# A change to a kernel

A Trainium2 kernel in Tile. Each change is traced through the code before it is run; then its result is given, and at the end why.

## The inputs

The reference program's inputs, by name, type and shape:

~~~text
x: float32 [4, 256, 256]
itok_BxS_13_99985: int32 [4, 256]
ctx_2048: float32 [4, 256, 256]
itok_BxS_0_1023: int32 [4, 256]
mask_BxSx4224_bf0: bool [4, 256, 528]
L0_ffn_gate_w: float32 [256, 768]
L0_ffn_up_w: float32 [256, 768]
L0_ffn_down_w: float32 [768, 256]
L0_ffn_gate_scale: float32 [768]
L0_ffn_up_scale: float32 [768]
L0_ffn_down_scale: float32 [256]
L1_ffn_w1: float32 [704, 256]
L1_ffn_w2: float32 [256, 704]
L1_ffn_w3: float32 [704, 256]
L2_xattn_wq: float32 [256, 256]
L2_xattn_wk: float32 [256, 256]
L2_xattn_wv: float32 [256, 256]
L2_xattn_wo: float32 [256, 256]
L2_ffn_gate_w: float32 [1024, 256]
L2_ffn_gate_b: float32 [1024]
L2_ffn_val_w: float32 [1024, 256]
L2_ffn_val_b: float32 [1024]
L2_ffn_out_w: float32 [256, 1024]
L2_ffn_out_b: float32 [256]
L3_xattn_W_kvc: float32 [256, 64]
L3_xattn_W_dq: float32 [256, 96]
L3_xattn_W_uq: float32 [96, 2048]
L3_xattn_W_qr: float32 [96, 1024]
L3_xattn_W_uk: float32 [64, 2048]
L3_xattn_W_kr: float32 [64, 64]
L3_xattn_W_uv: float32 [64, 2048]
L3_xattn_W_o: float32 [2048, 256]
L3_ffn_gate_w: float32 [256, 64]
L3_ffn_gate_proj_w: float32 [64, 256, 96]
L3_ffn_up_proj_w: float32 [64, 256, 96]
L3_ffn_down_proj_w: float32 [64, 96, 256]
~~~

## The kernel

This version passes the check below. Parts that the changes do not touch are left out, as marked.

~~~python
from contextlib import ExitStack
from functools import partial
import numpy as np
import concourse.bacc as bacc
import concourse.bass as bass
import concourse.tile as tile
from concourse import mybir
from concourse._compat import with_exitstack
from concourse.bass_utils import run_bass_kernel_spmd
from concourse.masks import make_identity
F32 = mybir.dt.float32
BF16 = mybir.dt.bfloat16
I32 = mybir.dt.int32
AF = mybir.ActivationFunctionType
ALU = mybir.AluOpType
AX = mybir.AxisListType
P = 128
B, S, D = 4, 256, 256
NTOK = B * S
NT = NTOK // P
CH = 512
NCH = NTOK // CH
TPC = CH // P
LN_EPS = 1e-5
QEPS = 1e-5
ROUND = 1.5 * 2.0**23
# ... lines 27 to 32 left out
NEG = 1e30
E3, I3, K3 = 64, 96, 8
ORDERED = {mybir.EngineType.PE, mybir.EngineType.DVE, mybir.EngineType.Activation,
           mybir.EngineType.Pool}
GROUP, WEIGHTS, FIRST = 4, 6, 2
AHEAD, ROW_HOMES = 7, 9
BOUND = (48, 48, 56, 58, 60, E3, E3, E3)
LOADS = ((0, 1), (2,), (3,), (4,), (5,), (6, 7))
EARLY_ADDS = 4
CAP = 192
HALF = P // 2
RPP = 2 * CAP // P
NROWS = E3 * CAP
NPAIR = NTOK * K3
NSTAGE = 9
HX = (0, 4, 5)
KEPT = (1, 3, 5)
DEEP = (7, 2, 6, 8)
HW = D + 1
def chunks_of(n):
    return [(i, min(P, n - i)) for i in range(0, n, P)]
PE, DVE, ACT, POOL, SP = "PE", "DVE", "ACT", "POOL", "SP"
REACH = 0.06
LAST, GAP = {PE: 0.12, ACT: 0.09, DVE: 0.05}, {POOL: 0.04}
NA2, NA4 = 18, 6
LANES = (3, 2)
LATER = 20.0
PULL, SKEW = 0.00368, 28.0
DUE = dict(x0=0.0, f0=50.0, x1=70.0, f1=100.0, x2=140.0, f2=190.0, q3=140.0, h3=260.0, t3=240.0)
DUE_WEIGHTS = dict(fp8=80.0, f1=170.0, p2=330.0, f2=160.0, win=250.0, kv=240.0, p3=200.0)
class Buf:
    def __init__(self, ap=None, role=None, slot=None, ready=None):
        self.ap, self.role, self.slot, self.ready, self.used = ap, role, slot, ready, 0.0
    def __getitem__(self, key):
        return self.ap[key]
class Op:
    def __init__(self, engine, us, reads=(), writes=(), new=(), func=None, kb=0):
        self.engine, self.us, self.reads, self.writes = engine, us, reads, writes
        self.new, self.func, self.kb = new, func, kb
class Join:
    def __init__(self, threads):
        self.threads = threads
class Thread:
    def __init__(self, gen, due):
        self.gen, self.due, self.done, self.request = gen, due, False, None
class Flow:
    def __init__(self):
        self.free = dict.fromkeys((PE, DVE, ACT, POOL, SP), 0.0)
        self.func, self.dma = None, 0.0
        self.roles, self.makers, self.threads, self.parts = {}, {}, [], {}
    def role(self, name, n, make=None):
        self.roles[name], self.makers[name] = [0.0] * n, make
    def part(self, name, role, ks):
        self.parts[name] = role, ks
    def slots(self, name):
        role, ks = self.parts.get(name, (name, None))
        times = self.roles[role]
        return [(times[k], k) for k in (range(len(times)) if ks is None else ks) if times[k] is not None]
    def go(self, gen, due=0.0):
        th = Thread(gen, due)
        self.threads.append(th)
        self.resume(th, None)
        return th
    def resume(self, th, value):
        try:
            th.request = th.gen.send(value)
            while isinstance(th.request, float):
                th.due, th.request = th.request, th.gen.send(None)
        except StopIteration:
            th.done = True
            self.threads.remove(th)
    def release(self, *bufs):
        for b in bufs:
            self.roles[b.role][b.slot] = max(b.used, b.ready or 0.0)
# ... lines 107 to 123 left out
    def take(self, spec):
        name, args = spec[0], spec[1:]
        k = min(self.slots(name))[1]
        name = self.parts.get(name, (name,))[0]
        self.roles[name][k] = None
        make = self.makers[name]
        return Buf(make(k, *args) if make else None, name, k)
    def run(self):
        while self.threads:
# ... lines 133 to 148 left out
            else:
# ... lines 150 to 160 left out
                if op.engine:
                    self.free[op.engine] = end + GAP.get(op.engine, 0.0)
                    whole += REACH + LAST.get(op.engine, 0.0)
                if op.kb:
                    self.dma = max(self.dma, end) + op.kb / 250.0
                    whole = self.dma + 2.0
                got = [self.take(spec) for spec in op.new]
                for b in op.reads:
                    b.used = max(b.used, whole)
                for b in list(op.writes) + got:
                    b.used, b.ready = max(b.used, whole), whole
                self.resume(th, got[0] if len(got) == 1 else got)
    @property
    def now(self):
        return max(self.free.values())
@with_exitstack
def model(ctx: ExitStack, tc: tile.TileContext, a: dict, out: bass.AP):
    nc = tc.nc
    PSUM = bass.MemoryType.PSUM
    const = ctx.enter_context(tc.tile_pool(name="const", bufs=1))
    small = ctx.enter_context(tc.tile_pool(name="small", bufs=6))
    dram = ctx.enter_context(tc.tile_pool(name="dram", bufs=1, space=bass.MemoryType.DRAM))
    before_experts = ExitStack()
    early = ctx.enter_context(tc.tile_pool(name="early", bufs=1))
    stage = before_experts.enter_context(tc.tile_pool(name="stage", bufs=1))
    acts = before_experts.enter_context(tc.tile_pool(name="acts", bufs=1))
    banks = before_experts.enter_context(tc.tile_pool(name="banks", bufs=1, space=PSUM))
    def scal(n, name):
        return small.tile([P, n], F32, tag=f"s{n}", name=name)
    def held(pool, shape, name, dtype=F32):
        return pool.tile(shape, dtype, tag=name, name=name)
    xb = [held(const, [P, 2, D], f"x{b}") for b in range(B)]
    def x_t(t):
        return xb[t // 2][:, t % 2, :]
    ident = held(const, [P, P], "ident")
    make_identity(nc, ident)
    identb = held(const, [P, P], "identb", BF16)
    nc.vector.tensor_copy(identb, ident)
    ones = held(const, [P, P], "ones")
    nc.gpsimd.memset(ones, 1.0)
    mhalf = held(const, [P, 1], "mhalf")
    nc.gpsimd.memset(mhalf, -0.5)
    rnd = held(const, [P, 2], "rnd")
    nc.gpsimd.memset(rnd[:, 0:1], ROUND)
    nc.gpsimd.memset(rnd[:, 1:2], -ROUND)
    order_of = held(const, [P, max(NT * E3, 2 * HW)], "order")
    nc.gpsimd.memset(order_of, 0.0)
    order = order_of[:, : NT * E3].rearrange("p (t e) -> p t e", t=NT)
    blank, blank_row = order_of[:, :HW], order_of[:, HW : 2 * HW]
    nc.gpsimd.memset(blank_row[:, D : D + 1].bitcast(I32), NPAIR)
    hs = dram.tile([NROWS, HW], F32, tag="hs", name="hs")
    yd = dram.tile([NPAIR, D], F32, tag="yd", name="yd")
    ctxT = held(early, [P, 2, NTOK], "ctxT")
    cx = held(early, [P, NT, D], "cx")
    ids = held(const, [P, 2 * NT], "ids", I32)
    idf = held(const, [P, 2 * NT], "idf")
    emask = held(early, [P, E0, NT], "emask")
    sc0 = held(early, [P, 12], "sc0")
    dsc0 = held(early, [P, D], "dsc0")
    b2o = held(early, [P, D], "b2o")
    q1_both = held(early, [P, 2, 2 * I1], "q1", BF16)
    q1 = [q1_both[:, k, :] for k in range(2)]
    q12 = held(early, [P, 2 * RPP * HW], "q12", BF16)
    q2 = [held(early, [P, 2 * I2], f"q2{k}", BF16) for k in range(3)]
    means = held(early, [P, 8], "means")
    wmask = held(early, [P, NT, S], "wmask", BF16)
    deep = held(early, [P, len(DEEP) * K3 * HW], "deep")
    kvc = held(const, [P, NT, KVC3], "kvc")
    kpos = held(early, [P, S], "kpos")
    mid = held(early, [P, NT], "mid")
    lower, upper = slice(0, KVC3), slice(KVC3, P)
# ... lines 232 to 238 left out
    wrot3 = held(const, [QC3, H3 * R3], "wrot3")
    gate3 = held(const, [P, 2, E3], "gate3")
    tri = held(const, [P, P], "tri", BF16)
    nc.gpsimd.memset(tri, 1.0)
# ... lines 243 to 247 left out
    nc.gpsimd.memset(onesb, 1.0)
    first_i = held(const, [P, E3], "first_i", I32)
    nc.gpsimd.iota(first_i, pattern=[[-CAP, E3]], base=NROWS, channel_multiplier=0)
    first = held(const, [P, E3], "first")
    nc.vector.tensor_copy(first, first_i)
    sel = held(const, [P, NT, E3], "sel", BF16)
    lgs = q1_both.rearrange("p k i -> p (k i)")[:, 2 * RPP * HW : 2 * RPP * HW + 2 * NT * E3]
    lgs = lgs.bitcast(F32).rearrange("p (t e) -> p t e", t=NT)
    tops = held(const, [P, NT, 2 * K3], "tops")
    rstds = held(const, [P, NT], "rstds")
    slots = held(const, [P, NT, K3], "slots", I32)
    over = held(const, [P, NT], "over")
    bound = held(const, [P, K3], "bound")
    for j in range(K3):
        nc.gpsimd.memset(bound[:, j : j + 1], float(NROWS - BOUND[j] * CAP))
    choice_w = held(const, [P, NT, K3], "choice_w")
    tick = held(const, [1, 1], "tick")
    nc.sync.dma_start(ids, a["ids"])
    for b in range(2):
        nc.sync.dma_start(xb[b], a["x"][b].rearrange("(h p) d -> p h d", p=P))
        for e in (2 * b, 2 * b + 1):
            cols = slice(e * S, (e + 1) * S)
# ... lines 270 to 283 left out
    ps = banks.tile([P, 2, NT], F32, tag="bank0", name="ps_far")
# ... lines 285 to 287 left out
    far_i = small.tile([P, 1], I32, tag="far_i", name="far_i", bufs=1)
# ... lines 289 to 306 left out
    def expert_parts(gu, dn):
        return (
            gu.rearrange("p (e c i) -> p e c i", e=GROUP, c=2), dn.rearrange("p (e d) -> p e d", e=GROUP)
        )
    def expert_sources(k):
        es = slice(k * GROUP, (k + 1) * GROUP)
        return a["w3_gu"][:, es, :, :], a["w3_dn"][:, es, :]
# ... lines 314 to 321 left out
    def home_parts(wt):
        return expert_parts(wt[:, : GROUP * 4 * I3], wt[:I3, GROUP * 4 * I3 :])
    def fetch(k, parts):
        for dst, source in zip(parts, expert_sources(k)):
            nc.sync.dma_start(dst, source)
    readers = []
    puts = [[] for _ in range(K3)]
    def needs(ld, group, wanted, reason):
        for w in wanted:
            tc.add_manual_dep(
                ld.ins, w.name,
                mybir.DependencyInfo(mybir.DependencyClass.Sync, mybir.DependencyReason.DATA),
                reason=reason,
            )
        tc.declare_no_dep(ld.ins, group=group, keep=wanted + readers, reason=reason)
        tc.add_to_no_dep_group(group, ld.ins)
        readers.append(ld.ins)
    hbs = {
        p: v[:, : 2 * RPP * HW].bitcast(F32).rearrange("p (j d) -> p j d", j=RPP)
        for p, v in enumerate(
            (q2[2], q1_both.rearrange("p k i -> p (k i)"), q12, wmask.rearrange("p t s -> p (t s)"))
        )
    }
    in_early = len(hbs)
    def fill_rows(p, since):
        ld = nc.sync.dma_start(
            hbs[p], hs[2 * p * CAP : 2 * (p + 1) * CAP, :].rearrange("(j p) d -> p j d", p=P)
        )
        wanted = [i for n, js in zip(since, puts[: 2 * p + 2]) for i in js[n:]]
        needs(ld, "put", wanted, "rows of these choices alone")
        tc.add_to_no_dep_group("rows", ld.ins)
    def layers(nk):
        flow = Flow()
        go, release = flow.go, flow.release
        def due(b, stage):
            return DUE[stage] + SKEW * b
        def maker(pool, tag):
            return lambda k, shape, name, dtype=F32: pool.tile(
                shape, dtype, tag=f"{tag}{k}", name=name
            )
        def stage_tile(k, name):
            if k in DEEP:
                o = DEEP.index(k) * K3 * HW
                return deep[:, o : o + K3 * HW]
            return stage.tile([P, K3 * HW], F32, tag=f"stg{k}", name=name)
# ... lines 367 to 378 left out
        def bank(shape, name):
            return ("bank", shape, name)
        def a2(shape, name, dtype=F32):
            return ("a2", shape, name, dtype)
        def a4(shape, name):
            return ("a4", shape, name)
        def sc(name):
            return ("sc", [P, 16], name)
        X = [Buf(ready=3.0 + t) for t in range(NT)]
        CT = [Buf(ready=5.0 + b) for b in range(B)]
# ... lines 389 to 398 left out
        WIN = [Buf() for _ in range(NT)]
        SEL = [Buf() for _ in range(NT)]
        def chunked(t, c):
            return t.rearrange("p (c i) -> p c i", c=c)
        def parts_of(name, c):
            return a[name].rearrange("(c p) i -> p c i", p=P)
        def loader():
            def fill(name, b):
                l = loads[name]
                l.ap, l.role, l.slot, l.ready, l.used = b.ap, b.role, b.slot, b.ready, b.used
            def put(buf, queue, kb, *pairs):
                engine = SP if queue is nc.sync else ACT
                yield Op(engine, 0.06 * len(pairs), (), (buf,), kb=kb)
                for dst, source in pairs:
                    queue.dma_start(dst, source)
            def stage_in(name, kb, pairs):
                b = yield Op(SP, 0.06, new=[("wq3" if name == "wq3" else "stg", name)], kb=kb)
                for dst, source in pairs(b.ap):
                    nc.sync.dma_start(dst, source)
                fill(name, b)
            def simple(name, c):
                return lambda t: [(chunked(t[:, : c * a[name].shape[1]], c), parts_of(name, c))]
# ... lines 421 to 533 left out
        def fp8_weights():
            for o in range(0, 2 * I0, CH):
                for k in range(2):
                    yield from fp8_piece(loads[("w0_gate", "w0_up")[k]], FP8[k][o // CH], o, CH)
            for o in range(0, 6 * D, CH):
                yield from fp8_piece(loads["w0_down"], FP8[2][o // CH], o, CH)
# ... lines 540 to 577 left out
        def halves(q):
            def parts(t):
                n = q.shape[1] // 2
                return [(t[:, k * n : (k + 1) * n], q[:, k * n : (k + 1) * n]) for k in range(2)]
            return parts
        def parts12(t):
            p = I1 - 5 * P
            return [(t[:, : 5 * D], q12[:, : 5 * D]), (t[:p, 5 * D : 6 * D], q12[:p, 5 * D : 6 * D])]
        Q1 = [Buf(), Buf(), Buf()]
        Q2 = [Buf(), Buf(), Buf()]
        def ffn1_weights():
            yield from ternary(halves(q1[0]), loads["w1_1"], I1 * D, 0, Q1[0])
            yield from ternary(halves(q1[1]), loads["w1_3"], I1 * D, 1, Q1[1])
            yield from ternary(parts12, loads["w1_2"], I1 * D, 2, Q1[2])
        def ffn2_weights():
            for k, name in enumerate(("w2_gate", "w2_val", "w2_out")):
                yield from ternary(halves(q2[k]), loads[name], I2 * D, 3 + k, Q2[k])
        def scaled_context():
            for b in range(B):
                yield Op(POOL, 1.6, (CX,), (CX4[b],))
                v = cx[:, 2 * b : 2 * b + 2, :]
                nc.gpsimd.tensor_scalar(v, v, DH1**-0.5, None, ALU.mult)
        def product(dst, done, lhs, rhs, scale, reads):
            ps = yield Op(PE, 1.72, reads, new=[bank([P, 2, S], "ps_p2")])
            for c in range(2):
                for k in range(2):
                    nc.tensor.matmul(
                        ps.ap[:, c, :], lhs[:, k, c * P : (c + 1) * P], rhs[:, k, :],
                        start=k == 0, stop=k == 1,
                    )
            yield Op(ACT, 0.51, (ps,), (done,))
            nc.scalar.activation(dst, ps.ap, AF.Copy, scale=scale)
            release(ps)
        def w2(k):
            w = loads["w2_all"].ap[:, 2 * k * D : 2 * (k + 1) * D]
            return w.rearrange("p (c e) -> p c e", c=2)
        def mvo_of(k):
            return loads["mvo"].ap[:, k * 2 * S : (k + 1) * 2 * S].rearrange("p (c e) -> p c e", c=2)
        def products2():
            yield Op(None, 0.0, (loads["mvo"], loads["w2_all"]))
            for k, scale in ((0, D**-0.5), (1, 1.0)):
                yield from product(
                    mvo_of(k), MVO, w2(2 * k), w2(2 * k + 1), scale, (loads["w2_all"],)
                )
        def context2(b):
            gc = yield Op(None, 0.0, (loads["w2_all"],), new=[a4([P, 2, 2, S], "gc2")])
            keys = ctxT[:, :, b * S : (b + 1) * S]
            reads, done = (loads["w2_all"], CT[b]), Buf()
            yield from product(gc[:, 0], done, w2(0), keys, D**-0.5, reads)
            yield from product(gc[:, 1], done, keys, w2(3), 1.0, reads)
            g = GC2[b]
            g.ap, g.role, g.slot, g.ready, g.used = gc.ap, gc.role, gc.slot, done.ready, done.used
        def centred_gate():
            ps = yield Op(PE, 0.4, (GATE3,), new=[bank([P, E3], "ps_gm")])
            for dc in range(2):
                nc.tensor.matmul(ps.ap, ones, gate3[:, dc, :], start=dc == 0, stop=dc == 1)
            yield Op(DVE, 0.5, (ps,), (GATE3C,))
            for dc in range(2):
                nc.vector.scalar_tensor_tensor(
                    gate3[:, dc, :], ps.ap, -1.0 / D, gate3[:, dc, :], ALU.mult, ALU.add
                )
            release(ps)
        def windows():
            for t in range(NT):
                d = yield Op(POOL, 1.0, new=[a2([P, S], "d")])
                nc.gpsimd.tensor_scalar(d.ap, kpos, mid[:, t : t + 1], None, ALU.subtract)
                yield Op(POOL, 0.63, (d,), (d,))
                nc.gpsimd.tensor_mul(d.ap, d.ap, d.ap)
                yield Op(POOL, 1.05, (d,), (WIN[t],))
                nc.gpsimd.tensor_scalar(
                    wmask[:, t, :], d.ap, LOOKBACK**2 / 4.0, -NEG, ALU.is_gt, ALU.mult
                )
                release(d)
        def latent_steps(dst, ps, done):
            yield Op(ACT, 0.68, (ps,), (done,))
            nc.scalar.copy(dst[lower, 0], ps.ap[lower])
            nc.scalar.copy(dst[upper, 1], ps.ap[upper])
        def products3():
# ... lines 656 to 659 left out
            W = Buf()
# ... lines 661 to 693 left out
        def keys_values():
            yield Op(None, 0.0, (loads["keys3"],))
            keys3 = loads["keys3"].ap[:, : 2 * NTOK].rearrange("p (i s) -> p i s", i=2)
            for b in range(B):
                cols = slice(b * S, (b + 1) * S)
                K = Buf()
# ... lines 700 to 751 left out
        def norm_turned(b, dst, o):
            h = yield Op(None, 0.0, new=[a2([P, 2, D], "h")])
            yield from norms((2 * b, 2 * b + 1), h)
            ps = yield Op(PE, 0.5, (h,), new=[bank([P, 2, S], "tp_h")])
            for k in range(2):
                for dc in range(2):
                    nc.tensor.transpose(
                        ps.ap[:, dc, k * P : (k + 1) * P], h[:, k, dc * P : (dc + 1) * P], ident
                    )
            yield Op(ACT, 0.51, (ps,), (dst,))
            nc.scalar.copy(dst[:, :, o : o + S], ps.ap)
            release(h, ps)
        def add_to_x(t, y, ps):
            yield Op(DVE, 0.39, (ps,), (X[t],))
            nc.vector.tensor_add(x_t(t), y, x_t(t))
        def ctx_rows(dc, b, o, n):
            return ctxT[:, dc, b * S + o : b * S + o + n]
# ... lines 769 to 799 left out
        def turned(h, dst, o):
            ps = yield Op(PE, 0.5, (h,), new=[bank([P, 2, S], "tp_h")])
            for k in range(2):
                for dc in range(2):
                    nc.tensor.transpose(
                        ps.ap[:, dc, k * P : (k + 1) * P], h[:, k, dc * P : (dc + 1) * P], ident
                    )
            yield Op(ACT, 0.51, (ps,), (dst,))
            nc.scalar.copy(dst[:, :, o : o + S], ps.ap)
            release(ps)
        def few_normed(b, hT):
            h = yield Op(None, 0.0, new=[a2([P, 2, D], "h")])
            yield from norms((2 * b, 2 * b + 1), h)
            n = few_h[b]
            n.ap, n.role, n.slot, n.ready, n.used = h.ap, h.role, h.slot, h.ready, h.used
            yield from turned(n, hT, b % 2 * S)
# ... lines 816 to 903 left out
        def chunk_turned(c, at):
            hT = yield Op(None, 0.0, new=[a4([P, 2, CH], "hT")])
            yield Join([go(norm_turned(2 * c + k, hT, k * S), at) for k in range(2)])
            return hT
# ... lines 908 to 954 left out
        def last_use(key, *names):
            uses[key] -= 1
            if not uses[key]:
                for name in names:
                    loads[name].used = max(loads[name].used, flow.now)
                    release(loads[name])
# ... lines 961 to 1146 left out
        def first_experts():
            yield Join([keys_thread])
            for parts, k in first_weights:
                yield Op(SP, 0.12, (), (CX, *CT, *Q2), kb=1152)
                fetch(k, parts)
        def more_experts():
            for k, home in enumerate(homes):
                taken = [f"deep{n}" for n in (DEEP[:1], DEEP[2:3], DEEP[3:])[k]]
                yield Op(SP, 0.12, (ASKED,), new=[(n, "wt") for n in taken], kb=1152)
                fetch(FIRST + k, home_parts(home))
        waiting = [2] * B
        ASKED = Buf()
        before = [len(js) for js in puts]
        PUT = [Buf() for _ in range(K3)]
        def first_rows():
            for p in range(in_early - 1):
                yield Op(SP, 0.06, PUT[2 * p : 2 * p + 2], kb=386)
                fill_rows(p, before)
        def token_tile(t):
            b = t // 2
            at = due(b, "x1") + 5.0 * (t % 2)
            yield at
            yield from attention1(t, at)
            if t % 2 == 0:
                go(context2(b), due(b, "x2") - 10.0)
            yield due(b, "f1") + 5.0 * (t % 2)
            yield from ffn1(t)
            waiting[b] -= 1
            if not waiting[b]:
                go(batch(b), due(b, "x2"))
# ... lines 1177 to 1329 left out
        def qv(q):
            return q.ap[:, : H3 // 2 * S].rearrange("p (h s) -> p h s", h=H3 // 2)
        def softmax3(t, first, q, es, at):
            n, b = 4 // nk, t // 2
            keys3 = loads["keys3"].ap[:, : 2 * NTOK].rearrange("p (i s) -> p i s", i=2)
# ... lines 1335 to 1397 left out
        def tile3(t, q, lane, left):
# ... lines 1399 to 1450 left out
            release(lps, w)
        def normed_rows(t, hx, rows, row_data):
            yield Op(POOL, 0.2, (), (hx,))
            nc.gpsimd.iota(
# ... lines 1455 to 1473 left out
            hx.ready = hx.used = row_data[1].ready
        def scatter(t, hx, rows, row_data, places, at):
            for j in range(K3):
                yield at + LATER * j
# ... lines 1478 to 1491 left out
        def attention3(b):
            lane = yield Op(None, 0.0, new=[("lane3",)])
            q = yield Op(None, 0.0, new=[("stg", "q0"), ("stg", "q1")])
            yield from queries3(b, q)
            if b == B - 1:
                ASKED.ready = flow.now
            left = [2]
            for k in range(2):
                go(tile3(2 * b + k, q, lane, left), due(b, "h3") + 15.0 * k)
        with tc.manual_schedule(engines=ORDERED | {mybir.EngineType.SP}):
            go(loader())
            if nk == 1:
# ... lines 1504 to 1525 left out
    psum = ctx.enter_context(tc.tile_pool(name="psum", bufs=2, space=PSUM))
    def ps_mm(shape, name):
        return psum.tile(shape, F32, tag="mm", name=name, bufs=2)
    def ps_tp(shape, name, dtype=F32):
        return psum.tile(shape, dtype, tag="tp", name=name, bufs=1)
    def ps_acc(shape, name):
        return psum.tile(shape, F32, tag="acc", name=name, bufs=2)
    def layernorm(t, pool, bufs):
        st = small.tile([P, 6], F32, tag="bst", name="bst")
        nc.vector.bn_stats(st, x_t(t))
        mv = scal(2, "mv")
        nc.vector.bn_aggr(mv, st)
        rstd = scal(1, "rstd")
        nc.vector.tensor_scalar(rstd, mv[:, 1:2], LN_EPS, None, ALU.add)
        nc.gpsimd.tensor_tensor(rstd, rstd, mhalf, ALU.pow)
        h = pool.tile([P, D], F32, tag="h", name="h", bufs=bufs)
        nc.vector.tensor_scalar(h, x_t(t), mv[:, 0:1], rstd, ALU.subtract, ALU.mult)
        return h
    def add_to_x(t, y):
        nc.vector.tensor_add(x_t(t), y, x_t(t))
    moe = ctx.enter_context(tc.tile_pool(name="moe", bufs=2, reuse_waits="tile"))
    def moe_tile(shape, tag, bufs):
        return moe.tile(shape, F32, tag=tag, name=tag, bufs=bufs)
    diag = moe_tile([P, NT // 2, K3, P], "diag", 1)
    homes += [moe_tile([P, n_wt], f"wt{k}", 1) for k in range(len(homes), WEIGHTS)]
    row_homes = [moe_tile([P, RPP, HW], f"hb{k}", 1) for k in range(ROW_HOMES)]
    weights = [parts for parts, _ in first_weights]
    weights += [home_parts(homes[k % WEIGHTS]) for k in range(E3 // GROUP - FIRST)]
    def load_rows(p):
        if p not in hbs:
            hbs[p] = row_homes[p % ROW_HOMES]
        fill_rows(p, [0] * K3)
    late = held(const, [P, NT, K3], "late")
    part, kept, tot = (held(const, [P, NT], n) for n in ("part", "kept", "tot"))
    left, by_tile = scal(1, "left"), scal(NT, "by_tile")
    left_i = small.tile([P, 1], I32, tag="left_i", name="left_i", bufs=1)
    def wide(v):
        return v.unsqueeze(2).to_broadcast([P, NT, E3])
    with tc.manual_schedule(engines=ORDERED):
        nc.vector.tensor_tensor(
            late, tops[:, :, K3:], bound.unsqueeze(1).to_broadcast([P, NT, K3]), ALU.is_le
        )
        nc.vector.tensor_reduce(over, late, AX.X, ALU.max)
        ps = ps_acc([P, NT], "ps_over")
        nc.tensor.matmul(ps, ones, over, start=True, stop=True)
        nc.scalar.activation(by_tile, ps, AF.Copy, accum_out=left)
        nc.scalar.copy(left_i, left)
        nc.vector.tensor_sub(lgs, lgs, wide(tops[:, :, 0]))
        nc.vector.tensor_mul(lgs, lgs, wide(rstds))
        nc.scalar.activation(lgs, lgs, AF.Exp)
        nc.vector.tensor_mul(lgs, lgs, sel)
        nc.vector.tensor_reduce(tot, lgs, AX.X, ALU.add)
        nc.vector.reciprocal(tot, tot)
        nc.vector.tensor_mul(part, tot, over)
        nc.vector.tensor_sub(kept, tot, part)
    rv = nc.values_load(left_i[0:1, 0:1], min_val=0, max_val=NTOK)
    with tc.If(rv > 0):
        rwo = held(moe, [P, NT, E3], "rwo")
        nc.vector.tensor_mul(rwo, lgs, wide(part))
        spare = diag.rearrange("p t j q -> p (t j q)")
        hTs = [
            spare[:, c * 2 * CH : (c + 1) * 2 * CH].rearrange("p (k s) -> p k s", k=2)
            for c in range(NCH)
        ]
        for t in range(NT):
            h = layernorm(t, moe, 1)
            tp = ps_tp([P, 2, P], "tp_h")
            for dc in range(2):
                nc.tensor.transpose(tp[:, dc, :], h[:, dc * P : (dc + 1) * P], ident)
            nc.scalar.copy(hTs[t // TPC][:, :, t % TPC * P : (t % TPC + 1) * P], tp)
        with tc.For_i(0, E3, 1) as e:
            dn = moe_tile([I3, D], "dn_left", 1)
            nc.sync.dma_start(dn, a["w3_dn"][:, bass.ds(e, 1), :].rearrange("p e d -> p (e d)"))
            gu = moe_tile([P, 4 * I3], "gu_left", 1)
            nc.sync.dma_start(gu, a["w3_gu"][:, bass.ds(e, 1), :, :].rearrange("p e k i -> p (e k i)"))
            for c in range(NCH):
                pg, pu = ps_mm([I3, CH], "ps_g3"), ps_mm([I3, CH], "ps_u3")
                for ps, o in ((pg, 0), (pu[HALF:], I3), (pu[:HALF], P)):
                    for dc in range(2):
# ... lines 1605 to 1607 left out
                        )
                g = moe_tile([I3, CH], "g_left", 1)
                nc.scalar.activation(g, pg, AF.Silu)
                nc.vector.tensor_mul(g, pu, g)
                for k in range(TPC):
                    t = c * TPC + k
                    y = ps_acc([P, D], "ps_y")
                    nc.tensor.matmul(y, g[:, k * P : (k + 1) * P], dn, start=True, stop=True)
                    w = scal(1, "w_left")
                    nc.vector.tensor_copy(w, rwo[:, t, bass.ds(e, 1)])
                    nc.vector.scalar_tensor_tensor(x_t(t), y, w, x_t(t), ALU.mult, ALU.add)
    silu = small.tile([P, 1], F32, tag="silu", name="silu", bufs=1)
    eqs = moe_tile([P, K3, E3], "eqs", 1)
    backs, gats = [], {}
    late_rows = [q.bitcast(F32)[:, : NT // 2 * D] for q in (*q2, wmask.rearrange("p t s -> p (t s)"))]
    free_homes = [homes[k % WEIGHTS] for k in range(E3 // GROUP - FIRST, E3 // GROUP - FIRST + 4)]
    n_pairs = E3 // 2
    def choice_weights(t):
        top = tops[:, t, K3:].unsqueeze(2).to_broadcast([P, K3, E3])
        every = lambda v: v[:, t, :].unsqueeze(1).to_broadcast([P, K3, E3])
        nc.vector.tensor_tensor(eqs, every(order), top, ALU.is_equal)
        nc.vector.tensor_mul(eqs, eqs, every(lgs))
        nc.vector.tensor_reduce(choice_w[:, t, :], eqs, AX.X, ALU.add)
    tp_rows = ps_tp([P, 2, CH], "tp_hb")
    hbTs, acts, gs = (
        [moe_tile(shape, f"{name}{k}", 1) for k in range(2)]
        for name, shape in (
            ("hbT", [P, 2, RPP * P]), ("act", [I3, 2, CAP]), ("g4", [I3, 2, CAP])
        )
    )
    def rows_turned(p):
        hb, hbT = hbs[p], hbTs[p % 2]
        tp, turns = tp_rows, []
        for dc in range(2):
            for j in range(RPP):
                turned = nc.tensor.transpose(
                    tp[:, dc, j * P : (j + 1) * P], hb[:, j, dc * P : (dc + 1) * P], ident
                )
                tc.declare_no_dep(turned.ins, group="turned", reason="its copy is waited for")
                turns.append(turned.ins)
        for turn in turns:
            tc.add_to_no_dep_group("turned", turn)
        if p:
            copied = nc.scalar.copy(hbT, tp[:, :, : RPP * P])
            tc.declare_no_dep(copied.ins, group="rows turned", reason="its use is waited for")
            tc.add_to_no_dep_group("rows turned", copied.ins)
        else:
            nc.scalar.copy(hbT[:, 0], tp[:, 0, : RPP * P])
            nc.vector.tensor_copy(hbT[:, 1], tp[:, 1, : RPP * P])
        return hbT, turned
    def load_results(js, p):
        half = NT // 2
        for h in range(2):
            if js[0] in (0, 2, 3) and (h == 0 or js[0] == 0):
                g = free_homes.pop(0)[:, : NT * D]
            elif js[0] in (4, 5):
                g = late_rows[2 * (js[0] - 4) + h]
            elif js[0] == 6:
                g = (cx.rearrange("p t d -> p (t d)"), ctxT.rearrange("p c r -> p (c r)"))[h]
            else:
                continue
            g = g.rearrange("p (t j d) -> p t j d", j=len(js), d=D)
            n = 2 if js[0] == 6 else g.shape[1]
            for j in js:
                gats.setdefault(j, []).append(g)
            for t0 in range(0, g.shape[1], n):
                at = (h * half + t0) * P * K3
                source = yd[at : at + n * P * K3, :].rearrange("(t p j) d -> p t j d", p=P, j=K3)
                ld = nc.sync.dma_start(
                    g[:, t0 : t0 + n].rearrange("p t j d -> p t (j d)"),
                    source[:, :, js[0] : js[-1] + 1, :].rearrange("p t j d -> p t (j d)"),
                )
                needs(ld, "back", backs[: RPP * (p + 1)], "results of these choices alone")
    def result(t, j):
        gs = gats[j]
        n = NT // len(gs)
        return gs[t // n][:, t % n, j - min(js for js in LOADS if j in js)[0], :]
    def add_result(t, j):
        return nc.vector.scalar_tensor_tensor(
            x_t(t), result(t, j), choice_w[:, t, j : j + 1], x_t(t), ALU.mult, ALU.add
        )
    def sum_result(y, t, j):
        nc.tensor.matmul(
            y, diag[:, t // 2, j, :], result(t, j), start=j == 0, stop=j == K3 - 1
        )
    loaded = {}
    for js in LOADS:
        last = max(min(BOUND[j] - 1, E3 - K3 + j) // 2 for j in js)
        loaded[last] = js
    on_pe = [(t, j) for j in range(K3) for t in range(0, NT, 2)]
    on_dve = [(t, j) for j in range(K3) for t in range(1, NT, 2)]
    added_at = {n_pairs - 1 - EARLY_ADDS + k: tj for k, tj in enumerate(on_dve[:EARLY_ADDS])}
    lower, upper = slice(0, HALF), slice(HALF, P)
    mine = (slice(0, CAP), slice(CAP, 2 * CAP))
    whole = (slice(0, P), slice(HALF, CAP))
    rest = (slice(P, CAP), slice(0, HALF))
    def known(later, earlier):
        tc.add_manual_dep(
            later.ins, earlier.ins.name,
            mybir.DependencyInfo(mybir.DependencyClass.Sync, mybir.DependencyReason.DATA),
            reason="waited for where a wait is free",
        )
    products = {}
    def product_made(p, *muls):
        for mul in products.pop(p - 2, ()):
            tc.add_to_no_dep_group("products", mul.ins)
        for mul in muls:
            tc.declare_no_dep(mul.ins, group="products", reason="its use is waited for")
            tc.add_to_no_dep_group("gated", mul.ins)
        products.setdefault(p, []).extend(muls)
    def upper_sums(p, hbT, gu, g, act):
        ps = ps_mm([P, CAP], "ps_u3")
        for dc in range(2):
            for i, c in enumerate((lower, upper)):
# ... lines 1722 to 1725 left out
        for i, c in enumerate((lower, upper)):
            ready = nc.vector.tensor_mul(act[:HALF, i], ps[c], g[:HALF, i])
            made.append(ready)
        product_made(p, *made)
        return ready
    def main_sums(act, dn):
        y = ps_acc([P, 4, D], "ps_y")
        for i in range(2):
            nc.tensor.matmul(y[:, 2 * i], act[:, i, whole[i]], dn[:, i], start=True, stop=True)
        return y
    def rest_sums(y, act, dn):
        for i, c in enumerate((lower, upper)):
            mm = nc.tensor.matmul(y[c, 1], act[:, i, rest[i]], dn[:, i], start=True, stop=True)
        return mm
    def put_results(p, yb):
        for j in (0, 2, 1):
            put = nc.gpsimd.indirect_dma_start(
                out=yd[:, :],
                out_offset=bass.IndirectOffsetOnAxis(
                    ap=hbs[p][:, j, D : D + 1].bitcast(I32), axis=0
                ),
                in_=yb[:, j, :], in_offset=None, bounds_check=NPAIR - 1, oob_is_err=False,
            )
            tc.declare_no_dep(put.ins, group="back", reason="distinct rows")
            tc.add_to_no_dep_group("back", put.ins)
            backs.append(put.ins)
    def beside(p):
        if p < 2 * NT and p % 2 == 0:
            choice_weights(p // 2)
        n, m = len(on_pe), n_pairs - 2 * NT
        for t, j in on_pe[max(p - 2 * NT, 0) * n // m : max(p - 2 * NT + 1, 0) * n // m]:
            nc.vector.tensor_scalar(
                diag[:, t // 2, j, :], ident, choice_w[:, t, j : j + 1], None, ALU.mult
            )
        for q in range(p + AHEAD if p else AHEAD - 1, min(p + AHEAD + 1, n_pairs)):
            load_rows(q)
        if p in fetched:
            fetch(fetched[p], weights[fetched[p]])
        if p in loaded:
            load_results(loaded[p], p)
        if p in added_at:
            add_result(*added_at[p])
    early_groups = FIRST + len(DEEP) - 1
    fetched = {round(2.2 * k): early_groups + k for k in range(E3 // GROUP - early_groups)}
    def experts():
        for p in range(in_early - 1, AHEAD - 1):
            load_rows(p)
        nc.scalar.activation(silu, mhalf, AF.Silu)
        nc.vector.tensor_mul(lgs, lgs, wide(kept))
        hbT, turned = rows_turned(0)
        before = ready = None
        for p in range(n_pairs + 1):
            if p < n_pairs:
                e = 2 * p % GROUP
                gu, dn = (v[:, e : e + 2] for v in weights[2 * p // GROUP])
                ps = ps_mm([P, 2, CAP], "ps_gu")
                for i in range(2):
                    for dc in range(2):
                        nc.tensor.matmul(
                            ps[:, i], gu[:, i, dc, :P], hbT[:, dc, mine[i]], start=dc == 0, stop=dc == 1
                        )
                g = gs[p % 2]
                gated = nc.scalar.activation(g, ps[:I3], AF.Silu)
                tc.declare_no_dep(gated.ins, group="gated", reason="ordered through the sums before")
                tc.add_to_no_dep_group("gated", gated.ins)
                own = hbT
                act = acts[p % 2]
                if p == 0:
                    ready = upper_sums(p, own, gu, g, act)
                turned = None
                if p + 1 < n_pairs:
                    hbT, turned = rows_turned(p + 1)
                    if p > 0:
                        known(turned, ready)
                half = nc.vector.tensor_mul(act[HALF:], ps[I3:], g[HALF:])
                product_made(p, half)
            if p > 0:
                yb = hbs[p - 1][:, :, :D]
                y = main_sums(*before)
                if p < n_pairs:
                    ready = upper_sums(p, own, gu, g, act)
                else:
                    nc.scalar.copy(yb[:, ::2, :], y[:, :RPP:2])
                mm = rest_sums(y, *before)
                if p < n_pairs:
                    known(mm, half)
                    copied = nc.scalar.copy(yb, y[:, :RPP])
                    for group in ("back", "rows", "results"):
                        tc.declare_no_dep(copied.ins, group=group, reason="ordered through the rows' use")
                    tc.add_to_no_dep_group("results", copied.ins)
                else:
                    nc.scalar.copy(yb[:, 1, :], y[:, 1])
                put_results(p - 1, yb)
                beside(p - 1)
            if p < n_pairs:
                before = act, dn
    def sums():
        def store(t):
            nc.scalar.dma_start(out[t // 2, t % 2 * P : (t % 2 + 1) * P, :], x_t(t))
        ys = {t: (ps_mm if t < NT // 2 else ps_acc)([P, D], "ps_sum") for t in range(0, NT, 2)}
        put_out = nc.gpsimd.memset(tick, 0.0)
        for j in range(K3 - 2):
            for t in range(0, NT, 2):
                sum_result(ys[t], t, j)
        for t, j in on_dve[EARLY_ADDS : -NT]:
            add = add_result(t, j)
            tc.add_manual_dep(
                add.ins, put_out.ins.name,
                mybir.DependencyInfo(mybir.DependencyClass.Sync, mybir.DependencyReason.DATA),
                reason="the last results are on their way",
            )
        for t in range(0, NT, 2):
            for j in range(K3 - 2, K3):
                sum_result(ys[t], t, j)
                add_result(t + 1, j)
            store(t + 1)
            add_to_x(t, ys[t])
            store(t)
    with tc.manual_schedule(engines=ORDERED | {mybir.EngineType.SP}):
        experts()
        sums()
def rope_tables():
    half = R3 // 2
    inv = (1.0 / np.float32(10000.0) ** (np.arange(half, dtype=np.float32) / np.float32(half)))
    ang = np.arange(S, dtype=np.float32)[None, :] * inv.astype(np.float32)[:, None]
    cos, sin = np.cos(ang), np.sin(ang)
    return np.stack(
        [np.concatenate([cos, cos]), np.concatenate([-sin, sin])], axis=1
    ).astype(np.float32)
def halves_swapped(w, n):
    r, c = w.shape
    return w.reshape(r, c // n, 2, n // 2)[:, :, ::-1].reshape(r, c)
def by_head_transposed(w, n_heads):
    return w.reshape(w.shape[0], n_heads, -1).transpose(2, 1, 0)
def inner_columns(gu):
    gate, up = gu
    return np.concatenate([gate, up[..., HALF:], up[..., :HALF]], axis=-1)
def laid_out(i):
    by_tile = lambda v: v.reshape(NT, P).T
    cols = lambda v: v.reshape(-1, P).T
    gu = np.stack([i["L3_ffn_gate_proj_w"], i["L3_ffn_up_proj_w"]])
    arrays = {
# ... lines 1868 to 1899 left out
        "w3_gate": i["L3_ffn_gate_w"],
        "w3_gu": inner_columns(gu).reshape(E3, 2, P, 2 * I3).transpose(2, 0, 1, 3),
        "w3_dn": i["L3_ffn_down_proj_w"].transpose(1, 0, 2),
        "rope": rope_tables(),
    }
    return {k: np.ascontiguousarray(v) for k, v in arrays.items()}
def kernel(**inputs):
# ... lines 1907 to 1909 left out
    for name, v in arrays.items():
        in_map[f"in_{name}"] = v
        aps[name] = nc.dram_tensor(
            f"in_{name}", v.shape, mybir.dt.from_np(v.dtype), kind="ExternalInput"
        ).ap()
    out = nc.dram_tensor("out", (B, S, D), F32, kind="ExternalOutput").ap()
# ... lines 1916 to 1920 left out
~~~

## The check

Each version is built for the chip and then run in the instruction-level simulator with its race detector on. The run must end, and the outputs must be finite and agree with the reference within bounds. A version can fail by a data race, a semaphore race, a deadlock, NaN or inf, wrong values, a read of memory that it has not written, or a refusal by the build. The simulator fills memory that was never written with NaN and refuses most reads of bytes that still belong to an earlier tile. Tile gives a tile its slot at its first write; tiles of one tag take their slots in the order in which the code first writes them, while other ready work may be reordered; a deadlock over slots is found when the kernel is built. The race detector takes semaphore waits and drains, with what follows from them, as order. Queue order serves between TensorE's matmuls and transposes, except in the row-tile case below; on another engine it does not order a compute instruction's write after an earlier compute instruction's read, whatever the distance. It also counts as data races, when nothing orders them, two engines on one PSUM bank and 32-partition quadrant, reads included; two matmuls from different row tiles of one tiling mode into one bank and quadrant; and two Pool instructions in which different Q7 cores both read or both write the same 16 partitions, the cores being counted from each operand's start partition. A wait on an engine's compute instruction covers its earlier compute instructions. Most reads of SBUF or PSUM bytes last written under another tensor's name are refused, padding included.

## Change 1, to the kernel above

~~~diff
--- before.py
+++ after.py
@@ -210,6 +210,7 @@
     nc.gpsimd.memset(blank_row[:, D : D + 1].bitcast(I32), NPAIR)
     hs = dram.tile([NROWS, HW], F32, tag="hs", name="hs")
     yd = dram.tile([NPAIR, D], F32, tag="yd", name="yd")
+    wd = dram.tile([NPAIR, 1], F32, tag="wd", name="wd")
     ctxT = held(early, [P, 2, NTOK], "ctxT")
     cx = held(early, [P, NT, D], "cx")
     ids = held(const, [P, 2 * NT], "ids", I32)
@@ -1547,6 +1548,13 @@
     def moe_tile(shape, tag, bufs):
         return moe.tile(shape, F32, tag=tag, name=tag, bufs=bufs)
     diag = moe_tile([P, NT // 2, K3, P], "diag", 1)
+    part_of = [moe_tile([P, S], f"own{k}", 1) for k in range(4)] + [dsc0, b2o]
+    part_of += [
+        q.bitcast(F32)[:, k * S : (k + 1) * S]
+        for q in (q12, q1_both.rearrange("p k i -> p (k i)")[:, : 2 * RPP * HW]) for k in range(RPP)
+    ]
+    own_i, own, own_w = (moe_tile([P, RPP], n, 1) for n in ("own_i", "own", "own_w"))
+    own_from = moe_tile([P, NT * P // S, RPP], "own_from", 1)
     homes += [moe_tile([P, n_wt], f"wt{k}", 1) for k in range(len(homes), WEIGHTS)]
     row_homes = [moe_tile([P, RPP, HW], f"hb{k}", 1) for k in range(ROW_HOMES)]
     weights = [parts for parts, _ in first_weights]
@@ -1622,6 +1630,33 @@
     late_rows = [q.bitcast(F32)[:, : NT // 2 * D] for q in (*q2, wmask.rearrange("p t s -> p (t s)"))]
     free_homes = [homes[k % WEIGHTS] for k in range(E3 // GROUP - FIRST, E3 // GROUP - FIRST + 4)]
     n_pairs = E3 // 2
+    last = n_pairs - 1
+    def own_rows():
+        ld = nc.sync.dma_start(
+            own_i.bitcast(I32),
+            hs[2 * last * CAP :, D : D + 1].bitcast(I32).rearrange("(j p) o -> p (j o)", p=P),
+        )
+        needs(ld, "put", [i for js in puts for i in js], "rows of all choices")
+    def own_tokens():
+        nc.vector.tensor_copy(own, own_i.bitcast(I32))
+        nc.vector.tensor_scalar(own, own, 1.0 / K3, 0.5 / K3 - 0.5, ALU.mult, ALU.add)
+        nc.vector.tensor_scalar(own, own, ROUND, ROUND, ALU.add, ALU.subtract)
+        for k in range(NT * P // S):
+            nc.vector.tensor_scalar(own_from[:, k], own, float(k * S), None, ALU.subtract)
+        nc.vector.memset(own_w, 0.0)
+        nc.sync.dma_start(wd[:, :].rearrange("(t p j) o -> p t (j o)", p=P, j=K3), choice_w)
+    def own_weights(j):
+        nc.gpsimd.indirect_dma_start(
+            out=own_w[:, j : j + 1], out_offset=None, in_=wd[:, :],
+            in_offset=bass.IndirectOffsetOnAxis(ap=own_i[:, j : j + 1].bitcast(I32), axis=0),
+            bounds_check=NPAIR - 1, oob_is_err=False,
+        )
+    def own_part(j, k):
+        return part_of[j * (NT * P // S) + k]
+    def own_places(j, k):
+        nc.vector.tensor_scalar(
+            own_part(j, k), kpos, own_from[:, k, j : j + 1], own_w[:, j : j + 1], ALU.is_equal, ALU.mult
+        )
     def choice_weights(t):
         top = tops[:, t, K3:].unsqueeze(2).to_broadcast([P, K3, E3])
         every = lambda v: v[:, t, :].unsqueeze(1).to_broadcast([P, K3, E3])
@@ -1687,13 +1722,21 @@
             x_t(t), result(t, j), choice_w[:, t, j : j + 1], x_t(t), ALU.mult, ALU.add
         )
     def sum_result(y, t, j):
-        nc.tensor.matmul(
-            y, diag[:, t // 2, j, :], result(t, j), start=j == 0, stop=j == K3 - 1
-        )
+        nc.tensor.matmul(y, diag[:, t // 2, j, :], result(t, j), start=False, stop=j == K3 - 1)
+    def sum_x(y, t):
+        nc.tensor.matmul(y, ident, x_t(t), start=t % 2 == 0, stop=False)
+    def sum_scaled(y, t, j):
+        nc.tensor.matmul(y, ident, result(t, j), start=False, stop=j == K3 - 3)
+    def sum_own(y, t):
+        for j in (0, 2, 1):
+            k, o = divmod(t * P, S)
+            nc.tensor.matmul(
+                y, own_part(j, k)[:, o : o + P], hbs[last][:, j, :D], start=t % 2 == 1 and j == 0, stop=False
+            )
     loaded = {}
     for js in LOADS:
-        last = max(min(BOUND[j] - 1, E3 - K3 + j) // 2 for j in js)
-        loaded[last] = js
+        p = max(min(BOUND[j] - 1, E3 - K3 + j, E3 - 3) // 2 for j in js)
+        loaded.setdefault(p, []).append(js)
     on_pe = [(t, j) for j in range(K3) for t in range(0, NT, 2)]
     on_dve = [(t, j) for j in range(K3) for t in range(1, NT, 2)]
     added_at = {n_pairs - 1 - EARLY_ADDS + k: tj for k, tj in enumerate(on_dve[:EARLY_ADDS])}
@@ -1761,10 +1804,20 @@
             load_rows(q)
         if p in fetched:
             fetch(fetched[p], weights[fetched[p]])
-        if p in loaded:
-            load_results(loaded[p], p)
+        for js in loaded.get(p, ()):
+            load_results(js, p)
+        if p == FIRST:
+            own_rows()
+        if p == 2 * NT - 1:
+            own_tokens()
+        if p in own_at:
+            own_weights(own_at[p])
+        if 0 <= p - own_first - 2 < RPP * NT * P // S:
+            own_places(*divmod(p - own_first - 2, NT * P // S))
         if p in added_at:
             add_result(*added_at[p])
+    own_first = 2 * NT
+    own_at = {own_first + j * NT * P // S: j for j in range(RPP)}
     early_groups = FIRST + len(DEEP) - 1
     fetched = {round(2.2 * k): early_groups + k for k in range(E3 // GROUP - early_groups)}
     def experts():
@@ -1815,32 +1868,63 @@
                     tc.add_to_no_dep_group("results", copied.ins)
                 else:
                     nc.scalar.copy(yb[:, 1, :], y[:, 1])
+                    beside(p - 1)
+                    break
                 put_results(p - 1, yb)
                 beside(p - 1)
             if p < n_pairs:
                 before = act, dn
     def sums():
-        def store(t):
-            nc.scalar.dma_start(out[t // 2, t % 2 * P : (t % 2 + 1) * P, :], x_t(t))
-        ys = {t: (ps_mm if t < NT // 2 else ps_acc)([P, D], "ps_sum") for t in range(0, NT, 2)}
+        def store(queue, t):
+            queue.dma_start(out[t // 2, t % 2 * P : (t % 2 + 1) * P, :], x_t(t))
+        first = [ps_mm([P, D], "ps_sum") for _ in range(2)]
+        second = [ps_acc([P, 4, D], "ps_sums") for _ in range(2)]
+        ys = (
+            first[0], tp_rows[:, 0, :D], first[1], tp_rows[:, 1, :D],
+            second[0][:, 0], second[0][:, 2], second[1][:, 0], second[1][:, 2],
+        )
+        evens, odds = range(0, NT, 2), range(1, NT, 2)
         put_out = nc.gpsimd.memset(tick, 0.0)
-        for j in range(K3 - 2):
-            for t in range(0, NT, 2):
+        for t, j in on_dve[EARLY_ADDS : -NT]:
+            if j < K3 - 4:
+                add = add_result(t, j)
+                tc.add_manual_dep(
+                    add.ins, put_out.ins.name,
+                    mybir.DependencyInfo(mybir.DependencyClass.Sync, mybir.DependencyReason.DATA),
+                    reason="the last results are on their way",
+                )
+        def known_sums(t):
+            sum_x(ys[t], t)
+            for j in range(K3 - 4):
                 sum_result(ys[t], t, j)
-        for t, j in on_dve[EARLY_ADDS : -NT]:
-            add = add_result(t, j)
-            tc.add_manual_dep(
-                add.ins, put_out.ins.name,
-                mybir.DependencyInfo(mybir.DependencyClass.Sync, mybir.DependencyReason.DATA),
-                reason="the last results are on their way",
-            )
-        for t in range(0, NT, 2):
-            for j in range(K3 - 2, K3):
+        for t in evens[:-1]:
+            known_sums(t)
+        for t in range(NT - 2):
+            sum_own(ys[t], t)
+        known_sums(NT - 2)
+        for t in (NT - 2, NT - 1):
+            sum_own(ys[t], t)
+        for t in odds:
+            sum_x(ys[t], t)
+        for j in (K3 - 4, K3 - 3):
+            for t in odds:
+                nc.scalar.activation(
+                    result(t, j), result(t, j), AF.Copy, scale=choice_w[:, t, j : j + 1]
+                )
+            for t in evens:
                 sum_result(ys[t], t, j)
-                add_result(t + 1, j)
-            store(t + 1)
-            add_to_x(t, ys[t])
-            store(t)
+            for t in odds:
+                sum_scaled(ys[t], t, j)
+        for t in evens:
+            for j in (K3 - 2, K3 - 1):
+                sum_result(ys[t], t, j)
+            nc.scalar.copy(x_t(t), ys[t])
+            store(nc.scalar, t)
+            for j, v in ((K3 - 2, ys[t + 1]), (K3 - 1, x_t(t + 1))):
+                nc.vector.scalar_tensor_tensor(
+                    x_t(t + 1), result(t + 1, j), choice_w[:, t + 1, j : j + 1], v, ALU.mult, ALU.add
+                )
+            store(nc.sync, t + 1)
     with tc.manual_schedule(engines=ORDERED | {mybir.EngineType.SP}):
         experts()
         sums()
~~~

### Trace

1. Hunks in order.
   - DRAM tile `wd` [8192, 1].
   - Pool `moe`: `own0..3` [128, 256], `own_i`, `own`, `own_w` [128, 3], `own_from` [128, 4, 3]. `part_of` adds `dsc0`, `b2o` and fp32 views of `q12` and `q1_both`.
   - `own_rows`, `own_tokens`, `own_weights`, `own_places`.
   - `sum_result` loses its start; `sum_x`, `sum_scaled`, `sum_own` are new. `loaded` becomes lists with the cap `E3 - 3`.
   - `beside` gains calls. The last pair is no longer put to `yd`.
   - `sums` uses eight PSUM accumulators, including `tp_rows`.

2. Sizes of `part_of`. It has 4 + 2 + 3 + 3 = 12 entries, and `own_part(j, k)` indexes 4j + k, at most 11. `q12` holds 2·3·257 = 1542 bf16, or 771 fp32, and the views end at 768. The `q1_both` slice also ends at fp32 element 768, while `lgs` starts at bf16 element 1542, fp32 element 771. `lgs` is untouched.

3. Are `q12` and `q1_both` still live? They are `hbs[2]` and `hbs[1]`, put to `yd` for p = 2 and p = 1. `own_places` runs for p = 18..29: j=0 at 18..21, j=1 at 22..25, j=2 at 26..29. The views of entries 6..11 are first written at p = 24. From p = 4 `load_rows` uses `row_homes`. The new DVE writes join no no-dep group, so Tile orders them after the puts that read those bytes. `late_rows` uses `q2` and `wmask`, not these.

4. Token arithmetic. Pair id = 8·token + j. `own * 1/8 + (1/16 - 1/2)` gives token + j/8 - 0.4375, between token - 0.4375 and token + 0.4375; adding and subtracting ROUND gives the token. Id 0 gives 0, id 8191 gives 1023, and padding id 8192 gives 1024. `own_from` subtracts 0, 256, 512, 768; padding leaves at least 256, outside columns 0..255 if `kpos` counts 0..255. The fill of `kpos` is left out; its use against `mid` in `windows` fits a position count.

5. Weights. `choice_weights(t)` runs at p = 0, 2, ..., 14, so `choice_w` is complete when p = 15 calls `own_tokens`. The DMA to `wd` has address (t·128+p)·8+j, the id order used for `yd`. Gathers come at p = 16, 20, 24, each before its `own_places` at 18, 22, 26. `own_w` is zeroed first, so a gather skipped for id 8192 leaves 0. Dependencies through `wd` and `own_w` are ordinary ones.

6. `own_rows` at p = 2 reads rows 62·192 = 11904 to 12287, 384 = 3·128, column D as int32. `needs` keeps every entry of `puts`, so it waits for all scatters. The row mapping `(j p)` equals that of `fill_rows`, so `own_i[:, j]` names the same rows as `hbs[31][:, j]`. One point is the grouping `(j o)` with o of size 1 over a strided j; o adds no element, so the pattern is one strided dimension.

7. Is `yd` read where it is never written? The p = 31 puts are gone, so ids that chose experts 62 and 63 get no result row, yet `load_results` reads all ids. With (5,) at min(63, 61, 61)//2 = 30 and (6, 7) at min(63, 62, 61)//2 = 30 and min(63, 63, 61)//2 = 30, those rows are read. Correct sums need zeros there. The printed setup makes two zero areas: `blank_row`, carrying id NPAIR, which fits padding rows of `hs`, and a separate `blank` without an id. The unchanged kernel also has over-bound choices that get no result row, with kept weight zero, which likewise needs a finite `yd`. The DMA that uses `blank` is left out. The printed lines point to a zeroed `yd` but do not prove it, and no failure can be shown.

8. Completeness of the loads. At p = 30 they follow `put_results(30)`, so `backs[:93]` is every put. Choice 5 reaches expert 61 at most, pair 30. Choice 4 is bounded by 59, pair 29. Both entries at p = 30 are kept by `setdefault(...).append`. Destinations are `late_rows` 2, 3 and `cx`, `ctxT`, as before.

9. PSUM space. `mm` 2 banks, `tp` [128, 2, 512] 2 banks, `acc` two tiles of 4 KiB, 4 banks: 8 in total. The accumulators sit at mm0, tp bank 0, mm1, tp bank 1, acc0 at 0 and 2 KiB, acc1 at 0 and 2 KiB. Each has its own bank, so no group's start clears another's bits: the Trainium skill's PSUM page says the clear covers the whole 2 KiB bank.

10. Starts. Even t: `sum_x` starts, then j = 0..3, own, 4..7. Odd t: `sum_own` at j = 0 starts (order 0, 2, 1), then `sum_x`, then scaled 4 and 5. For t = 6 `known_sums(6)` precedes `sum_own` of 6. First writes to `acc` tiles run acc0 at t = 4, then acc1 at t = 6, matching creation order. No slot cycle follows: earlier `y` readers precede all of this.

11. Is `tp_rows` free of its last reader? The last ACT copy to `hbT` for pair 31 joined "rows turned", and its transposes joined "turned". The new matmuls declare nothing, so their write waits for that copy. Transposes and matmuls are both on TensorE and use the full row tile, so queue order serves.

12. Each term once. Odd t: j = 0 through `added_at` (p = 27..30), j = 1..3 from `on_dve[4:24]` filtered to j < 4, j = 4, 5 scaled in place by ACT then added, j = 6, 7 by DVE. `sum_x` for odd t reads x after those adds. The j = 6 step writes x from PSUM, and j = 7 adds to it. Even t: ACT copies the full sum, x included. Nothing is doubled.

13. `sum_own` reads `hbs[31][:, j, :D]`, written by the last ACT copies `yb[:, ::2]` and `yb[:, 1]` without exemptions. The operands are SBUF in and PSUM out. The DVE step has one PSUM tensor input, within the PSUM page's limit of one. ACT reads bank ys[t] while DVE reads ys[t+1] and TensorE writes later banks: all differ.

14. The early `break` comes after `beside(31)`, where 31 - 18 = 13 is outside 0..11. Removed with the puts is only Pool work on `hbs[31]`. The ordering of the DVE adds by `put_out` remains.

15. Space. `own0..3` add 4 KiB and the rest is small. `deep` is 32896 B, `diag` 16 KiB and the row homes 27756 B. Several sizes are left out, so the total cannot be formed.

16. Weighing. No certain fault was found. The riskiest new access is the read of `yd` rows for experts 62 and 63; the only printed support is the zero area `blank`, with its DMA unseen. The riskiest reuse, `tp_rows`, is closed by the undeclared matmul write. The forecast is a pass, with an unwritten `yd` as the main reserve.

Verdict before the run: it passes the check (chance of passing: 73 in 100).

### Result

The version passed the check. It also gave the right result on a Trainium2 chip.

## Why change 1 passed

A near version read memory that it had not written, or went out of bounds:

~~~text
RuntimeError: Attempt to read data for sbuf tensor diag_10665 (id: 1207) accessed memory that's potentially conflicting with
  - keys3_1502 (line 367, id: 232)
~~~

From that version to this one:

~~~diff
--- before.py
+++ after.py
@@ -1869,4 +1869,5 @@
                 else:
                     nc.scalar.copy(yb[:, 1, :], y[:, 1])
+                    beside(p - 1)
                     break
                 put_results(p - 1, yb)
~~~

The place where it could most easily have broken is the last trip of `beside`. The new branch at p = 32 ends in `break`, so it bypasses the `beside(p - 1)` that follows `put_results`. The added `beside(p - 1)` before the `break` keeps that call.

`beside(31)` loads no rows, fetches nothing and adds nothing. `loaded` now stops at 30 and `added_at` at 30. It still builds diagonals: n = 32, m = 32 - 16 = 16, so the slice is `on_pe[30:32]`, which is (4, 7) and (6, 7). These are `diag[:, 2, 7, :]` and `diag[:, 3, 7, :]`. In `sums`, `sum_result(ys[t], t, j)` reads them at j = 7 for t = 4 and t = 6.

The near version differs only by lacking this call, so nothing writes those two blocks. Its message names a read of `diag` whose bytes still belong to `keys3`, an earlier tile. The reader is likely the j = 7 matmul, since the message gives no instruction. The rule, that most reads of bytes still belonging to an earlier tile are refused, comes from the check and the message. The kernel before the change reached `beside(31)` because its last trip had no `break`.

The trace in hindsight. Step 14 comes nearest to the deciding place, but tests only the `own_places` index, 31 - 18 = 13. It does not say that `beside(31)` writes the last two diagonals, `on_pe[30:32]`, so the riskiest place was passed over. Steps 9 to 12, on banks, starts and terms, hold when recounted. Step 7 rests on left-out lines for the fill of `yd` and for over-bound choices. The pass settles that those rows read as finite and do no harm to the values. It also settles the `kpos` fill of step 4, the grouping of step 6 and the space doubt of step 15.

To carry over. When a change adds a `break` to the last trip of a software-pipelined loop, list every call that the `break` skips and evaluate its index slices for that trip. Here the last slice held two `diag` blocks that `sums` reads.
